# A change to a kernel

A Trainium2 kernel in raw Bass. Each change is traced through the code before it is run; then its result is given, and at the end why.

## The inputs

From the reference program:

~~~python
kernel_name = 'mk_gnn_ffn_d1_gnn_r8_4f9b85'
~~~

The reference program's inputs, by name, type and shape:

~~~text
x: float32 [6250, 256]
src: int32 [200000]
dst: int32 [200000]
L0_gnn_Wq: float32 [256, 256]
L0_gnn_bq: float32 [256]
L0_gnn_Wk: float32 [256, 256]
L0_gnn_bk: float32 [256]
L0_gnn_Wv: float32 [256, 256]
L0_gnn_bv: float32 [256]
L0_gnn_Wskip: float32 [256, 256]
L0_gnn_bskip: float32 [256]
L0_gnn_gamma: float32 [256]
L0_gnn_beta: float32 [256]
L0_ffn_W_gat: float32 [256, 16]
L0_ffn_att_src: float32 [4, 4]
L0_ffn_att_dst: float32 [4, 4]
L0_ffn_b_gat: float32 [16]
L0_ffn_ln_gamma: float32 [16]
L0_ffn_ln_beta: float32 [16]
L0_ffn_W1: float32 [4, 256, 512]
L0_ffn_b1: float32 [4, 512]
L0_ffn_W2: float32 [4, 512, 256]
L0_ffn_b2: float32 [4, 256]
L0_ffn_edge_index: int32 [2, 131072]
~~~

## The kernel

This version passes the check below. Parts that the changes do not touch are left out, as marked.

~~~python
from contextlib import ExitStack
import concourse.bass as bass
from concourse import mybir
F32 = mybir.dt.float32
I32 = mybir.dt.int32
BF16 = mybir.dt.bfloat16
F16 = mybir.dt.float16
ALU = mybir.AluOpType
ACT = mybir.ActivationFunctionType
AX = mybir.AxisListType
P = 128
N, D = 6250, 256
NW = -(-N // P)
NPAD = NW * P
TAIL = N - (NW - 1) * P
HEADS = 8
DH = D // HEADS
HW = DH + 1
E = 200000
G = 4
NG = -(-E // (G * P))
# ... lines 22 to 28 stand in the diff
TG = G * HEADS
BIG = float(2.0 ** 100)
SCALE = float(DH) ** -0.5
EPS = 1e-5
PAD_DST = 8192
RE = 131072
RH, NE = 4, 4
RD = RH * NE
RV = RD + RH
RT = RE // P
RG = 8
# ... lines 40 to 44 left out
CW = 7
NB = NW // CW
CN = CW * P
# ... lines 48 to 53 left out
def bc(ap, shape):
    return ap.broadcast_to(shape)
def edge_tables(nc, k, src, dst):
    with ExitStack() as ctx:
        sb = lambda n, s, d: ctx.enter_context(nc.sbuf_tensor(n, s, d))
# ... lines 59 to 75 left out
        bank = [ctx.enter_context(nc.psum_tensor(f"et{i}", [P, 512], F32)) for i in range(4)]
        padded, landed, dve, turned, evac, stored, made, mm = (
            nc.alloc_semaphore(n) for n in ("et_padded", "et_landed", "et_dve", "et_turned", "et_evacuated",
# ... lines 79 to 82 left out
        with nc.Block() as block:
            @block.sync
            def _(sp):
                for a, row in ((src, src_row), (dst, dst_row)):
                    sp.dma_start(row[:, 0:KROW - 1, :], a[0:e0].rearrange("(k r p) -> r k p", r=P, p=P)).then_inc(landed, 16)
                sp.wait_ge(padded, 2)
                for a, row in ((src, src_row), (dst, dst_row)):
                    sp.dma_start(row[0:full, KROW - 1, :], a[e0:e0 + full * P].rearrange("(r p) -> r p", p=P)).then_inc(landed, 16)
                    sp.dma_start(row[full:full + 1, KROW - 1, 0:rest], a[e0 + full * P:E].rearrange("(r p) -> r p", r=1)).then_inc(landed, 16)
                sp.wait_ge(dve, 6)
                for b in range(KROW):
                    sp.dma_start(k.reset_d[P * b:P * (b + 1), :, :], bc(reset_row[:, b:b + 1, :], [P, HEADS, P])).then_inc(stored, 16)
                sp.wait_ge(stored, 16 * KROW)
            @block.gpsimd
            def _(pool):
# ... lines 98 to 105 left out
                pool.iota(steps[:, :], [[1, NS]], base=0, channel_multiplier=0, allow_small_or_imprecise_dtypes=True).then_inc(made, 1)
                pool.wait_ge(made, 8)
                pool.affine_select(out=k.ident[:, :], in_=k.ident[:, :], compare_op=ALU.not_equal, fill=1.0,
                                   base=0, pattern=[[-1, P]], channel_multiplier=1).then_inc(made, 1)
            @block.vector
            def _(v):
                d = Count(dve)
                v.memset(src_row[:, KROW - 1, :], 0).then_inc(padded, 1)
                v.memset(dst_row[:, KROW - 1, :], PAD_DST).then_inc(padded, 1)
                v.wait_ge(landed, 96)
# ... lines 116 to 125 left out
                v.tensor_copy(k.ident_b[:, :], k.ident[:, :]).then_inc(made, 1)
                d.on(v.tensor_copy(ends[:, :], bc(k.ident[:, P - 1:P], [P, P])))
                for b in range(KROW):
                    n = min(P, NT - P * b)
                    at = slice(P * b, P * b + n)
                    ps = bank[b % 2]
                    v.wait_ge(turned, b + 1)
                    v.tensor_copy(k.src_i[:, at], ps[:, 0:n])
                    v.tensor_copy(k.dst_f[:, at], ps[:, P:P + n])
                    v.tensor_copy(k.last_b[:, at], ps[:, 2 * P:2 * P + n]).then_inc(evac, 1)
# ... lines 136 to 153 left out
            def _(pe):
                pe.wait_ge(made, 9)
                pe.wait_ge(dve, 7)
                for b in range(KROW):
                    if b >= 2:
                        pe.wait_ge(evac, b - 1)
                    for j, row in enumerate((srcf_row, dstf_row, last_row)):
                        t = pe.transpose(bank[b % 2][:, j * P:(j + 1) * P], row[:, b, :], k.ident[:, :])
                    t.then_inc(turned, 1)
                pe.wait_ge(evac, KROW)
                pe.wait_ge(dve, 8)
# ... lines 165 to 300 stand in the diff
    def __add__(self, n):
        return Step(self.base, self.offset + n)
    @property
    def v(self):
        return self.base * LOOP + self.offset
    @property
    def slot(self):
        return self.offset % LOOP
# ... lines 309 to 314 stand in the diff
        ps = lambda n, s, d: ctx.enter_context(nc.psum_tensor(n, s, d))
        KV = [sb(f"KV{i}", [P, G, 2 * D], F32) for i in range(LOOP)]
        idx = [sb(f"idx{i}", [P, G], I32) for i in range(LOOP)]
        off = [sb(f"off{i}", [P, G], F32) for i in range(LOOP)]
        square = sb("square", [P, G, P], BF16)
        oh = [sb(f"oh{i}", [P, G, P], BF16) for i in range(LOOP)]
# ... lines 321 to 326 stand in the diff
        seg_max = sb("seg_max", [P, G, HEADS], BF16)
        tile_max = sb("tile_max", [P, HEADS], F32)
        m_new = sb("m_new", [P, HEADS], BF16)
        m_fall = sb("m_fall", [P, HEADS], F32)
        fac = [sb(f"fac{i}", [P, HEADS], F32) for i in range(2)]
# ... lines 332 to 335 left out
        small_ps = ps("small_ps", [P, 4, P], F32)
        lgT_ps, runT_ps, ref_ps = small_ps[0:TG, 0, :], small_ps[:, 1, 0:TG], small_ps[:, 2, 0:TG]
        max_ps = ps("max_ps", [P, 512], F32)
        agg_ps = ps("agg_ps", [P, 512], F32)
        names = ("idx", "idx_seen", "off", "square", "oh", "turned", "ohT", "q", "prod", "lg", "lgT", "running", "small",
                 "seg_max", "max", "tile_max", "m_new", "m_fall", "m_all", "fac", "dl", "p", "msg", "oh32", "agg",
# ... lines 342 to 347 stand in the diff
            with eng.Fori(0, (RUN - 1) // LOOP) as j:
                for c in range(LOOP):
                    body(Step(j, c + 1), False)
        def load(eng, tab, s, hi):
            return eng.value_load(tab[0:1, bass.ds(s.v, 1)], min_val=0, max_val=hi)
        with nc.Block() as block:
            @block.gpsimd
            def _(pool):
                def gather(s, first):
                    if not first:
                        pool.wait_ge(ok["msg"], s.v - (LOOP - 1))
                    g = load(pool, k.g_tab, s, NT - G)
                    pool.tensor_copy(idx[s.slot][:, :], k.src_i[:, bass.ds(g, G)]).then_inc(ok["idx"], 1)
                    pool.wait_ge(ok["idx"], s.v + 1)
                    pool.sem_inc(ok["idx_seen"], 1)
                    for t in range(G):
                        pool.indirect_dma_start(out=KV[s.slot][:, t, :], out_offset=None, in_=k.kv_d,
                                                in_offset=bass.IndirectOffsetOnAxis(ap=idx[s.slot][:, t:t + 1], axis=0)
                                                ).then_inc(kv_landed[s.slot], 16)
                for i in range(LOOP):
                    gather(Step(0, i), True)
                with pool.Fori(1, LOADS // LOOP) as j:
                    for c in range(LOOP):
                        gather(Step(j, c), False)
                for s in kv_landed:
                    pool.wait_ge(s, 16 * G * (LOADS // LOOP))
            @block.sync
            def _(sp):
# ... lines 376 to 381 stand in the diff
                for i in range(LOOP):
                    resets(Step(0, i), True)
# ... lines 384 to 390 stand in the diff
                def offsets(s):
                    g = load(v, k.g_tab, s, NT - G)
                    v.tensor_scalar(off[s.slot][:, :], k.dst_f[:, bass.ds(g, G)], -1.0, k.wbase[:, bass.ds(s.v, 1)],
                                    ALU.mult, ALU.add).then_inc(ok["off"], 1)
                def product(s):
                    v.wait_ge(kv_landed[s.slot], (s.turn + 1) * (16 * G))
                    v.wait_ge(ok["q"], s.v + 1)
                    v.tensor_tensor(prod[:, :, :], KV[s.slot][:, :, 0:D], Q[s.offset % 2][:, :, :], ALU.mult).then_inc(ok["prod"], 1)
# ... lines 399 to 402 left out
                def scan(s):
                    v.wait_ge(ok["lgT"], s.v + 1)
                    v.wait_ge(reset_landed[s.slot], (s.turn + 1) * 16)
                    v.tensor_tensor_scan(running[:, :], reset[s.slot][:, :], lgT_ps, -BIG, ALU.add, ALU.max).then_inc(ok["running"], 1)
                def segment_max(s):
                    g = load(v, k.g_tab, s, NT - G)
                    v.wait_ge(ok["small"], s.v + 1)
                    v.scalar_tensor_tensor(out=seg_max[:, :, :], in0=bc(k.last_b[:, bass.ds(g, G)].unsqueeze(2), [P, G, HEADS]),
                                           scalar=1.0 / BIG, in1=runT_ps.rearrange("p (t h) -> p t h", h=HEADS),
                                           op0=ALU.mult, op1=ALU.mult).then_inc(ok["seg_max"], 1)
                def accumulate(s):
                    w = load(v, k.w_tab, s, NW - 1)
                    acc = k.acc[:, bass.ds(w, 1), :].rearrange("p a (h e) -> p (a h) e", e=HW)
                    v.wait_ge(ok["fac"], s.v + 1)
                    v.wait_ge(ok["acc"], s.v + 1)
                    v.tensor_tensor(acc, acc, bc(fac[s.offset % 2][:, :].unsqueeze(2), [P, HEADS, HW]), ALU.mult).then_inc(ok["scaled"], 1)
                    v.wait_ge(ok["agg"], s.v + 1)
                    v.wait_ge(ok["scaled"], s.v + 1)
                    v.tensor_tensor(acc, acc, agg_ps[:, 0:HEADS * HW].rearrange("p (h e) -> p h e", e=HW), ALU.add).then_inc(ok["acc"], 1)
                def body(s, first):
# ... lines 423 to 432 left out
                    v.tensor_tensor(m_fall[:, :], m_all, m_new[:, :], ALU.subtract).then_inc(ok["m_fall"], 1)
                    product(s + 2)
                    segment_max(s + 1)
                    v.wait_ge(ok["m_fall"], s.v + 1)
                    v.tensor_scalar(m_all, m_new[:, :], 1.0, None, ALU.mult).then_inc(ok["m_all"], 1)
                    v.wait_ge(ok["small"], s.v + 2)
                    v.tensor_tensor(dl[:, :], lg[s.slot][:, :], ref_ps, ALU.subtract).then_inc(ok["dl"], 1)
                    offsets(s + 4)
                    logits(s + 2)
                    if not first:
                        accumulate(s + (-1))
                    v.wait_ge(ok["p"], s.v + 1)
                    v.tensor_tensor(msg[:, :, :, 0:DH], KV[s.slot][:, :, D:2 * D].rearrange("p t (h d) -> p t h d", d=DH),
                                    bc(msg[:, :, :, DH:HW], [P, G, HEADS, DH]), ALU.mult).then_inc(ok["msg"], 1)
                for i in range(LOOP):
                    offsets(Step(0, i))
                v.memset(k.acc[:, :, :], 0.0).then_inc(ok["acc"], 1)
                v.memset(k.m_all[:, :, :], -BIG).then_inc(ok["cleared"], 1)
                product(Step(0, 0))
                logits(Step(0, 0))
                scan(Step(0, 0))
                segment_max(Step(0, 0))
                product(Step(0, 1))
                logits(Step(0, 1))
# ... lines 457 to 460 left out
            def _(act):
                def one_hot(s, first):
                    act.wait_ge(ok["off"], s.v + 1)
                    if not first:
                        act.wait_ge(ok["oh"], s.v)
                    for t in range(G):
                        q = act.activation(square[:, t, :], k.iota_b[:, :], ACT.Square, bias=off[s.slot][:, t:t + 1])
                    q.then_inc(ok["square"], 1)
                    act.wait_ge(ok["square"], s.v + 1)
                    act.activation(oh[s.slot][:, :, :], square[:, :, :], ACT.Relu, bias=k.one[:, :], scale=-1.0).then_inc(ok["oh"], 1)
                def turn_copy(s):
                    act.wait_ge(ok["turned"], s.v + 1)
                    act.copy(ohT[s.slot][:, :, :], ohT_ps[:, :, :]).then_inc(ok["ohT"], 1)
                def widen(s):
                    act.wait_ge(ok["oh"], s.v + 1)
                    act.copy(oh32[s.offset % 2][:, :, :], oh[s.slot][:, :, :]).then_inc(ok["oh32"], 1)
                def body(s, first):
                    act.wait_ge(ok["m_fall"], s.v + 1)
                    act.activation(fac[s.offset % 2][:, :], m_fall[:, :], ACT.Exp, scale=SCALE).then_inc(ok["fac"], 1)
                    act.wait_ge(ok["dl"], s.v + 1)
                    if not first:
                        act.wait_ge(ok["agg"], s.v)
                    act.activation(msg[:, :, :, DH:HW], dl[:, :].rearrange("p (t h a) -> p t h a", h=HEADS, a=1), ACT.Exp,
                                   scale=SCALE).then_inc(ok["p"], 1)
                    widen(s + 1)
                    one_hot(s + 4, False)
                    turn_copy(s + 4)
                for i in range(LOOP):
                    one_hot(Step(0, i), i == 0)
                    turn_copy(Step(0, i))
                widen(Step(0, 0))
                walk(act, body)
            @block.tensor
            def _(pe):
                def turn(s):
                    pe.wait_ge(ok["oh"], s.v + 1)
                    for t in range(G):
# ... lines 498 to 509 stand in the diff
                    pe.wait_ge(ok["lg"], s.v + 1)
                    pe.transpose(lgT_ps, lg[s.slot][:, :], k.ident[:, :]).then_inc(ok["lgT"], 1)
                def maxima(s):
                    g = load(pe, k.g_tab, s, NT - G)
                    pe.wait_ge(ok["seg_max"], s.v + 1)
                    for t in range(G):
                        at = max_ps[:, t * HEADS:(t + 1) * HEADS]
                        pe.matmul(at, k.ones_b[:, :], k.negbig[:, 0:HEADS], start=True, stop=False)
                        pe.matmul(at, oh[s.slot][:, t, :], bc(k.last_b[:, bass.ds(g + t, 1)], [P, HEADS]), start=False, stop=False)
                        m = pe.matmul(at, oh[s.slot][:, t, :], seg_max[:, t, :], start=False, stop=True)
                    m.then_inc(ok["max"], 1)
                def body(s, first):
                    pe.wait_ge(ok["m_new"], s.v + 1)
                    for t in range(G):
                        pe.matmul(ref_ps[:, t * HEADS:(t + 1) * HEADS], ohT[s.slot][:, t, :], m_new[:, :], start=True, stop=True)
                    pe.transpose(runT_ps, running[:, :], k.ident[0:TG, 0:TG]).then_inc(ok["small"], 1)
                    maxima(s + 1)
                    queries(s + 3)
                    turn(s + 4)
                    turn_logits(s + 2)
                    pe.wait_ge(ok["oh32"], s.v + 1)
                    pe.wait_ge(ok["msg"], s.v + 1)
                    for t in range(G):
                        m = pe.matmul(agg_ps[:, 0:HEADS * HW], oh32[s.offset % 2][:, t, :],
                                      msg[:, t, :, :].rearrange("p h e -> p (h e)"), start=(t == 0), stop=(t == G - 1))
                    m.then_inc(ok["agg"], 1)
                for i in range(LOOP):
                    if i:
                        pe.wait_ge(ok["ohT"], i)
                    turn(Step(0, i))
                queries(Step(0, 0))
                queries(Step(0, 1))
                turn_logits(Step(0, 0))
                pe.wait_ge(ok["running"], 1)
                pe.transpose(runT_ps, running[:, :], k.ident[0:TG, 0:TG]).then_inc(ok["small"], 1)
# ... lines 545 to 555 left out
class Chain:
    def __init__(self, eng, sem, turn, per_turn):
        self.eng, self.sem, self.base, self.n, self.per_turn = eng, sem, turn * per_turn, 0, per_turn
# ... lines 559 to 562 left out
    def wait(self):
        self.eng.wait_ge(self.sem, self.base + self.n)
    def done(self):
        assert self.n == self.per_turn, self.n
def node_update(nc, k, gamma, beta, w_gat):
    with ExitStack() as ctx:
        sb = lambda n, s, d: ctx.enter_context(nc.sbuf_tensor(n, s, d))
        ps = lambda n, s, d: ctx.enter_context(nc.psum_tensor(n, s, d))
        xs = [sb(f"nu_xs{i}", [P, CW, 3 * D], F32) for i in range(2)]
# ... lines 572 to 578 left out
        stats = sb("nu_stats", [P, CW, 6], F32)
        mv = sb("nu_mv", [P, CW, 2], F32)
        rstd = sb("nu_rstd", [P, CW], F32)
        eps = sb("nu_eps", [P, 1], F32)
        turn_ps = [ps(f"nu_turn{i}", [P, 4, P], F32) for i in range(4)]
        h_ps = [ps(f"nu_h{i}", [RD, 512], F32) for i in range(2)]
        const, ready, dve, s_stats, s_in, s_gelu, s_var, s_sqrt, turned, xt_ok, h_ok, h_read = (
            nc.alloc_semaphore(f"nu_{n}") for n in ("constants", "eps", "dve", "stats", "preact", "gelu", "variance", "sqrt", "turned", "xT", "h", "h_read"))
        landed = [nc.alloc_semaphore(f"nu_landed{i}") for i in range(2)]
        stored = [nc.alloc_semaphore(f"nu_stored{i}") for i in range(2)]
        half, K = NB // 2, 43
        HALFN = CN // 2
        parts = ((0, 4), (4, CW))
        with nc.Block() as block:
            @block.sync
            def _(sp):
                sp.dma_start(gam[:, :], bc(gamma.unsqueeze(0), [P, D])).then_inc(const, 16)
                sp.dma_start(bet[:, :], bc(beta.unsqueeze(0), [P, D])).then_inc(const, 16)
                sp.dma_start(wg[:, :, :], w_gat.rearrange("(c p) n -> p c n", p=P)).then_inc(const, 16)
                def load(i, s):
                    sp.dma_start(xs[s][:, :, :], k.xs_d[bass.ds(i * CN, CN), :].rearrange("(w p) f -> p w f", p=P)).then_inc(landed[s], 16)
                def turn(j, s, first, last):
                    i = j * 2 + s
                    sp.wait_ge(dve, (i + 1) * K)
                    sp.dma_start(k.x2_d[bass.ds(i * CN, CN), :].rearrange("(w p) f -> p w f", p=P), x2[s][:, :, :]).then_inc(stored[s], 16)
                    if not last:
                        load(i + 2, s)
# ... lines 606 to 618 left out
            def _(v):
                v.memset(eps[:, :], EPS).then_inc(ready, 1)
                v.wait_ge(const, 48)
                def normalise(ch, src, dst, nth):
# ... lines 623 to 635 left out
                def turn(j, s, first, last):
                    i = j * 2 + s
                    ch = Chain(v, dve, i, K)
                    acc = k.acc[:, bass.ds(i * CW, CW), :].rearrange("p w (h e) -> p w h e", e=HW)
# ... lines 640 to 672 left out
            def _(act):
# ... lines 674 to 677 left out
                def turn(j, s, first, last):
# ... lines 679 to 691 left out
            def _(pe):
                pe.wait_ge(const, 48)
                def turn(j, s, first, last):
# ... lines 695 to 710 left out
def route_tables(nc, k, edge_index, att_src, att_dst):
    with ExitStack() as ctx:
        sb = lambda n, s, d: ctx.enter_context(nc.sbuf_tensor(n, s, d))
# ... lines 714 to 725 left out
        landed, made, dve, turned, top_in, top_ok, tab, stored = (nc.alloc_semaphore(f"rt_{n}") for n in (
            "landed", "constants", "dve", "turned", "max_in", "max", "tables", "stored"))
        with nc.Block() as block:
            @block.sync
            def _(sp):
                sp.dma_start(ends[:, :, :], edge_index.rearrange("a (p c) -> p a c", p=P)).then_inc(landed, 16)
                for i, a in enumerate((att_src, att_dst)):
                    sp.dma_start(att[:, i, :], bc(a.rearrange("h e -> (h e)").unsqueeze(0), [P, RD])).then_inc(landed, 16)
                sp.wait_ge(tab, 1)
                sp.dma_start(k.src_tab_d.rearrange("(w p) f -> p w f", p=P), k.node_src[:, :, :]).then_inc(stored, 16)
                sp.dma_start(k.dst_tab_d.rearrange("(w p) f -> p w f", p=P), k.node_dst[:, :, :]).then_inc(stored, 16)
                sp.wait_ge(stored, 32)
            @block.gpsimd
            def _(pool):
                pool.iota(iota6[:, :], [[1, BLK]], base=0, channel_multiplier=0, allow_small_or_imprecise_dtypes=True).then_inc(made, 1)
                pool.iota(part[:, :], [[0, 1]], base=0, channel_multiplier=1, allow_small_or_imprecise_dtypes=True).then_inc(made, 1)
                pool.iota(k.iota_span[:, :], [[1, 3 * CH]], base=0, channel_multiplier=0, allow_small_or_imprecise_dtypes=True).then_inc(made, 1)
                pool.wait_ge(top_in, 1)
                pool.partition_all_reduce(top[:, 1, :], top[:, 0, :], P, bass.bass_isa.ReduceOp.max).then_inc(top_ok, 1)
            @block.tensor
            def _(pe):
                for w in range(NW):
                    t = pe.transpose(hn_ps[w // 32][:, w % 32, :], k.hT[:, w * P:(w + 1) * P], k.ident[0:RD, 0:RD])
                t.then_inc(turned, 1)
            @block.vector
            def _(v):
# ... lines 752 to 793 left out
def route_edges(nc, k):
    with ExitStack() as ctx:
        sb = lambda n, s, d: ctx.enter_context(nc.sbuf_tensor(n, s, d))
# ... lines 797 to 802 left out
        split = [sb(f"re_split{i}", [P, RG, RV], BF16) for i in range(3)]
# ... lines 804 to 806 left out
        acc = [ctx.enter_context(nc.psum_tensor(f"re_acc{i}", [P, 512], F32)) for i in range(3)]
        names = ("idx", "idx_seen", "dve", "ee", "spread", "column", "tile", "zero", "last")
        ok = {n: nc.alloc_semaphore(f"re_{n}") for n in names}
        landed = [nc.alloc_semaphore(f"re_landed{i}") for i in range(2)]
        K = 8
# ... lines 812 to 834 left out
            def _(act):
                def body(j, s, first):
                    i = j * 2 + s
                    act.wait_ge(ok["dve"], i * K + 3)
                    act.activation(val[:, :, RD:RV], e[2][:, :, :], ACT.Exp).then_inc(ok["ee"], 1)
                walk(act, body)
# ... lines 841 to 891 left out
                def body(j, s, first):
                    i = j * 2 + s
                    pe.wait_ge(ok["spread"], i + 1)
                    for t in range(RG):
                        pe.wait_ge(ok["column"], i * RG + t + 1)
                        for q in range(3):
                            for c in range(3):
                                m = pe.matmul(acc[c][0:BLK * RV, 0:CH], spread[s][q][:, t, :], col_oh[t][:, c * CH:(c + 1) * CH],
                                              start=False, stop=False)
                        m.then_inc(ok["tile"], 1)
# ... lines 902 to 905 left out
def route_gates(nc, k, b_gat, ln_gamma, ln_beta):
    with ExitStack() as ctx:
        sb = lambda n, s, d: ctx.enter_context(nc.sbuf_tensor(n, s, d))
# ... lines 909 to 917 left out
        eps = sb("rg_eps", [P, 1], F32)
        score = sb("rg_score", [P, NW, NE], F32)
        tri = sb("rg_tri", [P, NE, NE], F32)
        bank = [ctx.enter_context(nc.psum_tensor(f"rg_ps{i}", [P, 4, P], F32)) for i in range(3)]
        landed, dve, turned, evac, stored, back, a_in, a_ok = (nc.alloc_semaphore(f"rg_{n}") for n in (
            "landed", "dve", "turned", "evacuated", "stored", "back", "act_in", "act"))
        full = (SPAN // P) * P
        with nc.Block() as block:
            @block.sync
            def _(sp):
                for i, a in enumerate((b_gat, ln_gamma, ln_beta)):
                    sp.dma_start(con[:, i, :], bc(a.unsqueeze(0), [P, RD])).then_inc(landed, 16)
                sp.wait_ge(evac, 4)
                for a in range(BLK):
                    cols = slice(a * RV, (a + 1) * RV)
                    sp.dma_start(k.sums_d[a * SPAN:a * SPAN + full, :].rearrange("(k p) f -> p k f", p=P), turned_sb[:, 0:full // P, cols]).then_inc(stored, 16)
                    sp.dma_start(k.sums_d[a * SPAN + full:(a + 1) * SPAN, :], turned_sb[0:SPAN - full, full // P, cols]).then_inc(stored, 16)
                sp.wait_ge(stored, 32 * BLK)
                sp.dma_start(r[:, 0:NW - 1, :], k.sums_d[0:(NW - 1) * P, :].rearrange("(w p) f -> p w f", p=P)).then_inc(back, 16)
                sp.dma_start(r[0:TAIL, NW - 1, :], k.sums_d[(NW - 1) * P:N, :]).then_inc(back, 16)
            @block.tensor
            def _(pe):
                for b in range(nblk):
                    n = min(P, 3 * CH - b * P)
                    t = pe.transpose(bank[b // 4][0:n, b % 4, 0:BLK * RV], k.sums[:, b * P:b * P + n], k.ident[0:BLK * RV, 0:BLK * RV])
                t.then_inc(turned, 1)
            @block.scalar
            def _(act):
                def step(n, out, in_, f, **kw):
                    act.wait_ge(a_in, n)
                    act.activation(out, in_, f, **kw).then_inc(a_ok, 1)
                step(1, u4[:, :, :], t4[:, :, :], ACT.Exp)
                step(2, one[2][:, :, :], one[1][:, :, :], ACT.Sqrt, bias=eps[:, :])
                step(3, u4[:, :, :], t4[:, :, :], ACT.Exp)
            @block.vector
            def _(v):
# ... lines 954 to 1020 left out
def experts(nc, k, w1, b1, w2, b2, out):
    with ExitStack() as ctx:
        sb = lambda n, s, d: ctx.enter_context(nc.sbuf_tensor(n, s, d))
# ... lines 1024 to 1032 left out
        landed, h_ok, gelu, y_ok, added, biased = (nc.alloc_semaphore(f"ex_{n}") for n in ("landed", "h", "gelu", "y", "added", "biased"))
        x_in = [nc.alloc_semaphore(f"ex_x{i}") for i in range(2)]
        stored = [nc.alloc_semaphore(f"ex_stored{i}") for i in range(2)]
        half, HALFN = NB // 2, CN // 2
        HT = 2 * FT
        YT = CW
        with nc.Block() as block:
            @block.sync
            def _(sp):
# ... lines 1042 to 1045 left out
                def load(i, s):
                    sp.dma_start(o[s][:, :, :], k.x2_d[bass.ds(i * CN, CN), :].rearrange("(w p) f -> p w f", p=P)).then_inc(x_in[s], 16)
                def turn(j, s, load_next, last=False):
                    i = j * 2 + s
                    sp.wait_ge(added, (i + 1) * (NE * YT))
                    if last:
                        sp.dma_start(out[(NB - 1) * CN:(NW - 1) * P, :].rearrange("(w p) f -> p w f", p=P), o[s][:, 0:CW - 1, :]).then_inc(stored[s], 16)
                        sp.dma_start(out[(NW - 1) * P:N, :], o[s][0:TAIL, CW - 1, :]).then_inc(stored[s], 16)
                    else:
                        sp.dma_start(out[bass.ds(i * CN, CN), :].rearrange("(w p) f -> p w f", p=P), o[s][:, :, :]).then_inc(stored[s], 16)
                        if load_next:
                            sp.wait_ge(stored[s], (j + 1) * 16)
                            load(i + 2, s)
# ... lines 1059 to 1069 left out
            def _(pe):
# ... lines 1071 to 1082 left out
                def turn(j, s, first, last):
# ... lines 1084 to 1102 left out
            def _(act):
                act.wait_ge(landed, 64)
                def turn(j, s, first, last):
                    i = j * 2 + s
                    for e in range(NE):
# ... lines 1108 to 1110 left out
                        for n in range(HT):
                            f, q = n // 2, n % 2
                            act.wait_ge(h_ok, u * HT + n + 1)
                            act.activation(hid[e % 2][:, f, q * HALFN:(q + 1) * HALFN], h_ps[n % 4][:, 0:HALFN], ACT.Gelu,
                                           bias=b1_sb[:, e, f:f + 1]).then_inc(gelu, 1)
                pairs(act, half, turn)
            @block.vector
            def _(v):
                v.wait_ge(landed, 64)
                def turn(j, s, first, last):
# ... lines 1121 to 1123 left out
                    for e in range(NE):
                        if not (first and s == 0 and e == 0):
                            v.wait_ge(biased, (i * NE + e) * CW)
                        for w in range(CW):
                            v.scalar_tensor_tensor(out=o[s][:, w, :], in0=b2_sb[:, e, :], scalar=gate(w, e), in1=o[s][:, w, :],
                                                   op0=ALU.mult, op1=ALU.add).then_inc(biased, 1)
                    v.wait_ge(biased, (i + 1) * (NE * CW))
                    for e in range(NE):
                        for w in range(CW):
# ... lines 1133 to 1136 left out
                            v.scalar_tensor_tensor(out=o[s][:, w, :], in0=y_ps[n % 4][:, 0:D], scalar=gate(w, e), in1=o[s][:, w, :],
                                                   op0=ALU.mult, op1=ALU.add).then_inc(added, 1)
                pairs(v, half, turn)
class Store:
    pass
def graph_layers(nc, x, src, dst, Wq, bq, Wk, bk, Wv, bv, Wskip, bskip, gamma, beta,
                 W_gat, att_src, att_dst, b_gat, ln_gamma, ln_beta, W1, b1, W2, b2, edge_index, out):
    k = Store()
    dram = lambda n, s: nc.dram_tensor(n, s, F32).ap()
# ... lines 1146 to 1151 stand in the diff
    k.sums_d = dram("sums_d", (BLK * SPAN, RV))
    with ExitStack() as whole:
        sb = lambda ctx, n, s, d: ctx.enter_context(nc.sbuf_tensor(n, s, d))
        k.ident = sb(whole, "ident", [P, P], F32)
        k.gates = sb(whole, "gates", [P, NW, NE], F32)
        k.acc = sb(whole, "acc", [P, NW, HEADS * HW], F32)
        with ExitStack() as walk:
# ... lines 1159 to 1163 left out
            k.src_i = sb(walk, "src_i", [P, NT], I32)
            k.dst_f = sb(walk, "dst_f", [P, NT], F32)
            k.last_b = sb(walk, "last_b", [P, NT], BF16)
            k.wbase = sb(walk, "wbase", [P, NS], F32)
            k.w_tab = sb(walk, "w_tab", [1, NS], I32)
# ... lines 1169 to 1175 stand in the diff
        with ExitStack() as route:
            k.node_src = sb(route, "node_src", [P, NW, RV], F32)
            k.node_dst = sb(route, "node_dst", [P, NW, 2 * RH], F32)
            with ExitStack() as ctx:
                k.hT = sb(ctx, "hT", [RD, NPAD], F32)
# ... lines 1181 to 1206 left out
~~~

## The check

Each version is built for the chip and then run in the instruction-level simulator with its race detector on. The run must end, and the outputs must be finite and agree with the reference within bounds. A version can fail by a data race, a semaphore race, a deadlock, NaN or inf, wrong values, a read of memory that it has not written, or a refusal by the build. The simulator fills memory that was never written with NaN and refuses most reads of bytes that still belong to an earlier tile. The race detector takes semaphore waits and drains, with what follows from them, as order. Queue order serves between TensorE's matmuls and transposes, except in the row-tile case below; on another engine it does not order a compute instruction's write after an earlier compute instruction's read, whatever the distance. It also counts as data races, when nothing orders them, two engines on one PSUM bank and 32-partition quadrant, reads included; two matmuls from different row tiles of one tiling mode into one bank and quadrant; and two Pool instructions in which different Q7 cores both read or both write the same 16 partitions, the cores being counted from each operand's start partition. A wait on an engine's compute instruction covers its earlier compute instructions. Most reads of SBUF or PSUM bytes last written under another tensor's name are refused, padding included.

## Change 1, to the kernel above

~~~diff
--- before.py
+++ after.py
@@ -22,7 +22,7 @@
 NT = NG * G
 KROW = -(-NT // P)
 STEPS = NG + NW - 1
-LOOP = 4
+LOOP = 6
 RUN = 1 + LOOP * (-(-(STEPS - 1) // LOOP))
 LOADS = RUN + LOOP - 1
 NS = RUN + 2 * LOOP - 1
@@ -165,136 +165,6 @@
                 pe.matmul(bank[2][:, 0:NG], ends[:, :], k.dst_f[:, G - 1:NT:G], start=True, stop=True).then_inc(mm, 1)
                 pe.wait_ge(dve, 12)
                 pe.matmul(bank[3][:, 0:NS], ones[:, :], passed[:, :], start=True, stop=True).then_inc(mm, 1)
-def project(nc, k, x, wts, biases):
-    with ExitStack() as ctx:
-        sb = lambda n, s, d: ctx.enter_context(nc.sbuf_tensor(n, s, d))
-        x_sb = k.acc[:, :, 0:D]
-        stats = sb("stats", [P, NW, 6], F32)
-        mean_var = sb("mean_var", [P, NW, 2], F32)
-        rstd = sb("rstd", [P, NW], F32)
-        eps = sb("eps", [P, 1], F32)
-        w_sb = sb("w_sb", [P, 2, 4 * D], F32)
-        b_sb = sb("b_sb", [P, 4 * D], F32)
-        xs = [sb(f"xs{i}", [P, 2 * D], F32) for i in range(2)]
-        xt = [sb(f"xt{i}", [P, 2, P], F32) for i in range(2)]
-        kv = [sb(f"kv{i}", [P, 2 * D], F32) for i in range(2)]
-        qf = sb("qf", [P, D], F32)
-        resid = sb("resid", [P, D], F32)
-        xt_ps = ctx.enter_context(nc.psum_tensor("xt_ps", [P, 2, P], F32))
-        kv_ps = [ctx.enter_context(nc.psum_tensor(f"kv_ps{i}", [P, 512], F32)) for i in range(2)]
-        qs_ps = [ctx.enter_context(nc.psum_tensor(f"qs_ps{i}", [P, 512], F32)) for i in range(2)]
-        names = ("pr_landed", "pr_padded", "pr_stats", "pr_aggr", "pr_sqrt", "pr_rstd", "pr_xn", "pr_turned", "pr_xt",
-                 "pr_products", "pr_q", "pr_hi", "pr_resid", "pr_mid", "pr_kv", "pr_skip", "pr_xstored")
-        (landed, padded, s_stats, s_aggr, s_sqrt, s_rstd, xn_ok, turned, xt_ok, prod_ok, q_ok, hi_ok, resid_ok,
-         mid_ok, kv_ok, skip_ok, xstored) = (nc.alloc_semaphore(n) for n in names)
-        kv_stored = [nc.alloc_semaphore(f"pr_kv_stored{i}") for i in range(2)]
-        xs_stored = [nc.alloc_semaphore(f"pr_xs_stored{i}") for i in range(2)]
-        half = NW // 2
-        def windows(eng, body):
-            body(0, 0, True, False)
-            body(0, 1, True, False)
-            with eng.Fori(1, half) as j:
-                body(j, 0, False, False)
-                body(j, 1, False, False)
-            body(half, 0, False, True)
-        with nc.Block() as block:
-            @block.sync
-            def _(sp):
-                sp.wait_ge(padded, 1)
-                sp.dma_start(x_sb[:, 0:NW - 1, :], x[0:(NW - 1) * P, :].rearrange("(w p) f -> p w f", p=P)).then_inc(landed, 16)
-                sp.dma_start(x_sb[0:TAIL, NW - 1, :], x[(NW - 1) * P:N, :]).then_inc(landed, 16)
-                for i in range(4):
-                    sp.dma_start(w_sb[:, :, i * D:(i + 1) * D], wts[i].rearrange("(c p) n -> p c n", p=P)).then_inc(landed, 16)
-                    sp.dma_start(b_sb[:, i * D:(i + 1) * D], bc(biases[i].unsqueeze(0), [P, D])).then_inc(landed, 16)
-                sp.wait_ge(landed, 160)
-                sp.dma_start(k.xs_d[:, 2 * D:3 * D].rearrange("(w p) f -> p w f", p=P), x_sb[:, :, :]).then_inc(xstored, 16)
-                def store(j, s, first, last):
-                    i = j * 2 + s
-                    sp.wait_ge(kv_ok, i + 1)
-                    sp.dma_start(k.kv_d[bass.ds(i * P, P), :], kv[s][:, :]).then_inc(kv_stored[s], 16)
-                    sp.wait_ge(skip_ok, i + 1)
-                    sp.dma_start(k.xs_d[bass.ds(i * P, P), 0:2 * D], xs[s][:, :]).then_inc(xs_stored[s], 16)
-                windows(sp, store)
-                sp.wait_ge(xstored, 16)
-                for s in range(2):
-                    sp.wait_ge(kv_stored[s], 16 * (half + 1 - s))
-                    sp.wait_ge(xs_stored[s], 16 * (half + 1 - s))
-            @block.scalar
-            def _(act):
-                act.wait_ge(s_aggr, 1)
-                act.activation(rstd[:, :], mean_var[:, :, 1], ACT.Sqrt, bias=eps[:, :]).then_inc(s_sqrt, 1)
-                def copy(j, s, first, last):
-                    i = j * 2 + s
-                    act.wait_ge(turned, i + 1)
-                    if not first:
-                        act.wait_ge(prod_ok, i - 1)
-                    act.copy(xt[s][:, :, :], xt_ps[:, :, :]).then_inc(xt_ok, 1)
-                windows(act, copy)
-            @block.tensor
-            def _(pe):
-                pe.wait_ge(landed, 160)
-                def turn(i, s, first):
-                    pe.wait_ge(xn_ok, i + 1)
-                    if not first:
-                        pe.wait_ge(xt_ok, i)
-                    for c in range(2):
-                        t = pe.transpose(xt_ps[:, c, :], xs[s][:, c * P:(c + 1) * P], k.ident[:, :])
-                    t.then_inc(turned, 1)
-                def products(j, s, first, last):
-                    i = j * 2 + s
-                    if not last:
-                        turn(i + 1, 1 - s, False)
-                    pe.wait_ge(xt_ok, i + 1)
-                    if not first:
-                        pe.wait_ge(skip_ok, i - 1)
-                    for c in range(2):
-                        pe.matmul(kv_ps[s][:, :], xt[s][:, c, :], w_sb[:, c, 0:2 * D], start=(c == 0), stop=(c == 1))
-                    for c in range(2):
-                        m = pe.matmul(qs_ps[s][:, :], xt[s][:, c, :], w_sb[:, c, 2 * D:4 * D], start=(c == 0), stop=(c == 1))
-                    m.then_inc(prod_ok, 1)
-                turn(0, 0, True)
-                windows(pe, products)
-            @block.vector
-            def _(v):
-                v.memset(x_sb[:, NW - 1, :], 0.0).then_inc(padded, 1)
-                v.memset(eps[:, :], EPS)
-                v.wait_ge(landed, 160)
-                with v.Fori(0, NW) as i:
-                    v.bn_stats(stats[:, bass.ds(i, 1), :], x_sb[:, bass.ds(i, 1), :]).then_inc(s_stats, 1)
-                v.wait_ge(s_stats, NW)
-                for i in range(NW):
-                    a = v.bn_aggr(mean_var[:, i, :], stats[:, i, :])
-                a.then_inc(s_aggr, 1)
-                v.wait_ge(s_sqrt, 1)
-                v.reciprocal(rstd[:, :], rstd[:, :]).then_inc(s_rstd, 1)
-                v.wait_ge(s_rstd, 1)
-                def normalise(i, s, first):
-                    if not first:
-                        v.wait_ge(xs_stored[s], ((i - s) // 2) * 16 if isinstance(i, int) else (i - s) * 8)
-                    v.tensor_scalar(xs[s][:, 0:D], x_sb[:, bass.ds(i, 1), :].rearrange("p a f -> p (a f)"),
-                                    mean_var[:, bass.ds(i, 1), 0:1].rearrange("p a f -> p (a f)"), rstd[:, bass.ds(i, 1)],
-                                    ALU.subtract, ALU.mult).then_inc(xn_ok, 1)
-                def evacuate(j, s, first, last):
-                    i = j * 2 + s
-                    if not last:
-                        normalise(i + 1, 1 - s, first and s == 0)
-                    v.wait_ge(prod_ok, i + 1)
-                    if not first:
-                        v.wait_ge(kv_stored[s], j * 16)
-                    v.tensor_tensor(qf[:, :], qs_ps[s][:, 0:D], b_sb[:, 2 * D:3 * D], ALU.add).then_inc(q_ok, 1)
-                    v.tensor_tensor(kv[s][:, :], kv_ps[s][:, :], b_sb[:, 0:2 * D], ALU.add).then_inc(kv_ok, 1)
-                    v.wait_ge(q_ok, i + 1)
-                    q3 = k.q3[:, bass.ds(i, 1), :].rearrange("p a f -> p (a f)")
-                    v.tensor_scalar(q3[:, 0:D], qf[:, :], 1.0, None, ALU.mult).then_inc(hi_ok, 1)
-                    v.tensor_tensor(xs[s][:, D:2 * D], qs_ps[s][:, D:2 * D], b_sb[:, 3 * D:4 * D], ALU.add).then_inc(skip_ok, 1)
-                    v.wait_ge(hi_ok, i + 1)
-                    v.tensor_tensor(resid[:, :], qf[:, :], q3[:, 0:D], ALU.subtract).then_inc(resid_ok, 1)
-                    v.wait_ge(resid_ok, i + 1)
-                    v.tensor_scalar(q3[:, D:2 * D], resid[:, :], 1.0, None, ALU.mult).then_inc(mid_ok, 1)
-                    v.wait_ge(mid_ok, i + 1)
-                    v.tensor_tensor(q3[:, 2 * D:3 * D], resid[:, :], q3[:, D:2 * D], ALU.subtract)
-                normalise(0, 0, True)
-                windows(v, evacuate)
 class Step:
     def __init__(self, base, offset):
         self.base, self.offset = base, offset
@@ -309,6 +179,146 @@
     @property
     def turn(self):
         return self.base + self.offset // LOOP
+    def from_(self, n):
+        return self.v >= n if isinstance(self.base, int) else self.offset + LOOP >= n
+def project(nc, k, x, wts, biases):
+    with ExitStack() as ctx:
+        sb = lambda n, s, d: ctx.enter_context(nc.sbuf_tensor(n, s, d))
+        ps = lambda n, s, d: ctx.enter_context(nc.psum_tensor(n, s, d))
+        x_sb = k.acc[:, :, 0:D]
+        stats = sb("stats", [P, NW, 6], F32)
+        mean_var = sb("mean_var", [P, NW, 2], F32)
+        rstd = sb("rstd", [P, NW], F32)
+        eps = sb("eps", [P, 1], F32)
+        w_sb = sb("w_sb", [P, 2, 4 * D], F32)
+        b_sb = sb("b_sb", [P, 4 * D], F32)
+        xs = [sb(f"xs{i}", [P, 2 * D], F32) for i in range(LOOP)]
+        kv = [sb(f"kv{i}", [P, 2 * D], F32) for i in range(LOOP)]
+        q3 = [sb(f"pq3_{i}", [P, 3 * D], BF16) for i in range(LOOP)]
+        xt = [sb(f"xt{i}", [P, 2, P], F32) for i in range(2)]
+        qf = sb("qf", [P, D], F32)
+        resid = sb("resid", [P, D], F32)
+        xt_ps = [ps(f"xt_ps{i}", [P, 2, P], F32) for i in range(2)]
+        kv_ps = [ps(f"kv_ps{i}", [P, 512], F32) for i in range(2)]
+        qs_ps = [ps(f"qs_ps{i}", [P, 512], F32) for i in range(2)]
+        names = ("landed", "padded", "stats", "aggr", "sqrt", "rstd", "xn", "turned", "xt",
+                 "products", "q", "hi", "resid", "mid", "lo", "kv", "skip", "xstored")
+        ok = {n: nc.alloc_semaphore(f"pr_{n}") for n in names}
+        kv_stored, xs_stored, q3_stored = ([nc.alloc_semaphore(f"pr_{n}_stored{i}") for i in range(LOOP)] for n in ("kv", "xs", "q3"))
+        LAST = (NW - 1) // LOOP
+        def windows(eng, body):
+            for i in range(LOOP):
+                body(Step(0, i), False)
+            with eng.Fori(1, LAST) as j:
+                for c in range(LOOP):
+                    body(Step(j, c), False)
+            body(Step(LAST, 0), True)
+        with nc.Block() as block:
+            @block.sync
+            def _(sp):
+                sp.wait_ge(ok["padded"], 1)
+                sp.dma_start(x_sb[:, 0:NW - 1, :], x[0:(NW - 1) * P, :].rearrange("(w p) f -> p w f", p=P)).then_inc(ok["landed"], 16)
+                sp.dma_start(x_sb[0:TAIL, NW - 1, :], x[(NW - 1) * P:N, :]).then_inc(ok["landed"], 16)
+                for i in range(4):
+                    sp.dma_start(w_sb[:, :, i * D:(i + 1) * D], wts[i].rearrange("(c p) n -> p c n", p=P)).then_inc(ok["landed"], 16)
+                    sp.dma_start(b_sb[:, i * D:(i + 1) * D], bc(biases[i].unsqueeze(0), [P, D])).then_inc(ok["landed"], 16)
+                sp.wait_ge(ok["landed"], 160)
+                sp.dma_start(k.xs_d[:, 2 * D:3 * D].rearrange("(w p) f -> p w f", p=P), x_sb[:, :, :]).then_inc(ok["xstored"], 16)
+                def store(s, last):
+                    rows = bass.ds(s.v * P, P)
+                    sp.wait_ge(ok["kv"], s.v + 1)
+                    sp.dma_start(k.kv_d[rows, :], kv[s.slot][:, :]).then_inc(kv_stored[s.slot], 16)
+                    sp.wait_ge(ok["skip"], s.v + 1)
+                    sp.dma_start(k.xs_d[rows, 0:2 * D], xs[s.slot][:, :]).then_inc(xs_stored[s.slot], 16)
+                    sp.wait_ge(ok["lo"], s.v + 1)
+                    sp.dma_start(k.q3_d[rows, :], q3[s.slot][:, :]).then_inc(q3_stored[s.slot], 16)
+                windows(sp, store)
+                sp.wait_ge(ok["xstored"], 16)
+                for i in range(LOOP):
+                    for stored in (kv_stored, xs_stored, q3_stored):
+                        sp.wait_ge(stored[i], 16 * (LAST + (i == 0)))
+            @block.scalar
+            def _(act):
+                act.wait_ge(ok["aggr"], 1)
+                act.activation(rstd[:, :], mean_var[:, :, 1], ACT.Sqrt, bias=eps[:, :]).then_inc(ok["sqrt"], 1)
+                def copy(s, last):
+                    act.wait_ge(ok["turned"], s.v + 1)
+                    if s.from_(2):
+                        act.wait_ge(ok["products"], s.v - 1)
+                    act.copy(xt[s.offset % 2][:, :, :], xt_ps[s.offset % 2][:, :, :]).then_inc(ok["xt"], 1)
+                windows(act, copy)
+            @block.tensor
+            def _(pe):
+                pe.wait_ge(ok["landed"], 160)
+                def turn(s):
+                    pe.wait_ge(ok["xn"], s.v + 1)
+                    if s.from_(2):
+                        pe.wait_ge(ok["xt"], s.v - 1)
+                    for c in range(2):
+                        t = pe.transpose(xt_ps[s.offset % 2][:, c, :], xs[s.slot][:, c * P:(c + 1) * P], k.ident[:, :])
+                    t.then_inc(ok["turned"], 1)
+                def products(s, last):
+                    if not last:
+                        turn(s + 1)
+                    p = s.offset % 2
+                    pe.wait_ge(ok["xt"], s.v + 1)
+                    if s.from_(2):
+                        pe.wait_ge(ok["skip"], s.v - 1)
+                    for bank, at in ((kv_ps[p], 0), (qs_ps[p], 2 * D)):
+                        for c in range(2):
+                            m = pe.matmul(bank[:, :], xt[p][:, c, :], w_sb[:, c, at:at + 2 * D], start=(c == 0), stop=(c == 1))
+                    m.then_inc(ok["products"], 1)
+                turn(Step(0, 0))
+                windows(pe, products)
+            @block.vector
+            def _(v):
+                v.memset(x_sb[:, NW - 1, :], 0.0).then_inc(ok["padded"], 1)
+                v.memset(eps[:, :], EPS)
+                v.wait_ge(ok["landed"], 160)
+                with v.Fori(0, NW) as i:
+                    v.bn_stats(stats[:, bass.ds(i, 1), :], x_sb[:, bass.ds(i, 1), :]).then_inc(ok["stats"], 1)
+                v.wait_ge(ok["stats"], NW)
+                for i in range(NW):
+                    a = v.bn_aggr(mean_var[:, i, :], stats[:, i, :])
+                a.then_inc(ok["aggr"], 1)
+                v.wait_ge(ok["sqrt"], 1)
+                v.reciprocal(rstd[:, :], rstd[:, :]).then_inc(ok["rstd"], 1)
+                v.wait_ge(ok["rstd"], 1)
+                def normalise(s):
+                    if s.from_(LOOP):
+                        v.wait_ge(xs_stored[s.slot], s.turn * 16)
+                    v.tensor_scalar(xs[s.slot][:, 0:D], x_sb[:, bass.ds(s.v, 1), :].rearrange("p a f -> p (a f)"),
+                                    mean_var[:, bass.ds(s.v, 1), 0:1].rearrange("p a f -> p (a f)"), rstd[:, bass.ds(s.v, 1)],
+                                    ALU.subtract, ALU.mult).then_inc(ok["xn"], 1)
+                def evacuate(s, last):
+                    p, split = s.offset % 2, q3[s.slot]
+                    v.wait_ge(ok["products"], s.v + 1)
+                    if s.from_(LOOP):
+                        v.wait_ge(kv_stored[s.slot], s.turn * 16)
+                        v.wait_ge(q3_stored[s.slot], s.turn * 16)
+                    v.tensor_tensor(qf[:, :], qs_ps[p][:, 0:D], b_sb[:, 2 * D:3 * D], ALU.add).then_inc(ok["q"], 1)
+                    v.tensor_tensor(kv[s.slot][:, :], kv_ps[p][:, :], b_sb[:, 0:2 * D], ALU.add).then_inc(ok["kv"], 1)
+                    v.wait_ge(ok["q"], s.v + 1)
+                    v.tensor_copy(split[:, 0:D], qf[:, :]).then_inc(ok["hi"], 1)
+                    v.tensor_tensor(xs[s.slot][:, D:2 * D], qs_ps[p][:, D:2 * D], b_sb[:, 3 * D:4 * D], ALU.add).then_inc(ok["skip"], 1)
+                    v.wait_ge(ok["hi"], s.v + 1)
+                    v.tensor_tensor(resid[:, :], qf[:, :], split[:, 0:D], ALU.subtract).then_inc(ok["resid"], 1)
+                    if not last:
+                        normalise(s + 2)
+                    v.wait_ge(ok["resid"], s.v + 1)
+                    v.tensor_copy(split[:, D:2 * D], resid[:, :]).then_inc(ok["mid"], 1)
+                    v.wait_ge(ok["mid"], s.v + 1)
+                    v.tensor_tensor(split[:, 2 * D:3 * D], resid[:, :], split[:, D:2 * D], ALU.subtract).then_inc(ok["lo"], 1)
+                normalise(Step(0, 0))
+                normalise(Step(0, 1))
+                for i in range(LOOP):
+                    evacuate(Step(0, i), False)
+                with v.Fori(1, LAST - 1) as j:
+                    for c in range(LOOP):
+                        evacuate(Step(j, c), False)
+                for c in range(LOOP):
+                    evacuate(Step(LAST - 1, c), c == LOOP - 1)
+                evacuate(Step(LAST, 0), True)
 def attend(nc, k):
     with ExitStack() as ctx:
         sb = lambda n, s, d: ctx.enter_context(nc.sbuf_tensor(n, s, d))
@@ -321,6 +331,7 @@
         ohT = [sb(f"ohT{i}", [P, G, P], BF16) for i in range(LOOP)]
         oh32 = [sb(f"oh32_{i}", [P, G, P], F32) for i in range(2)]
         reset = [sb(f"reset{i}", [TG, P], F32) for i in range(LOOP)]
+        q3 = [sb(f"q3_{i}", [P, 3 * D], BF16) for i in range(LOOP)]
         prod = sb("prod", [P, G, D], F32)
         lg = [sb(f"lg{i}", [P, TG], F32) for i in range(LOOP)]
         running = sb("running", [TG, P], F32)
@@ -342,6 +353,7 @@
                  "scaled", "acc", "cleared")
         ok = {n: nc.alloc_semaphore(f"at_{n}") for n in names}
         kv_landed = [nc.alloc_semaphore(f"at_kv_landed{i}") for i in range(LOOP)]
+        q3_landed = [nc.alloc_semaphore(f"at_q3_landed{i}") for i in range(LOOP)]
         reset_landed = [nc.alloc_semaphore(f"at_reset_landed{i}") for i in range(LOOP)]
         def walk(eng, body):
             body(Step(0, 0), True)
@@ -376,6 +388,8 @@
                 def resets(s, first):
                     if not first:
                         sp.wait_ge(ok["running"], s.v - (LOOP - 1))
+                    w = load(sp, k.w_tab, s, NW - 1)
+                    sp.dma_start(q3[s.slot][:, :], k.q3_d[bass.ds(w * P, P), :]).then_inc(q3_landed[s.slot], 16)
                     g = load(sp, k.g_tab, s, NT - G)
                     sp.dma_start(reset[s.slot][:, :], k.reset_d[bass.ds(g, G), :, :].rearrange("t h p -> (t h) p")
                                  ).then_inc(reset_landed[s.slot], 16)
@@ -384,7 +398,7 @@
                 with sp.Fori(1, LOADS // LOOP) as j:
                     for c in range(LOOP):
                         resets(Step(j, c), False)
-                for s in reset_landed:
+                for s in reset_landed + q3_landed:
                     sp.wait_ge(s, 16 * (LOADS // LOOP))
             @block.vector
             def _(v):
@@ -498,12 +512,12 @@
                         m = pe.transpose(ohT_ps[:, t, :], oh[s.slot][:, t, :], k.ident_b[:, :])
                     m.then_inc(ok["turned"], 1)
                 def queries(s):
-                    w = load(pe, k.w_tab, s, NW - 1)
+                    pe.wait_ge(q3_landed[s.slot], (s.turn + 1) * 16)
                     pe.wait_ge(ok["ohT"], s.v + 1)
                     for t in range(G):
                         for c in range(3):
                             m = pe.matmul(Q[s.offset % 2][:, t, :], ohT[s.slot][:, t, :],
-                                          k.q3[:, bass.ds(w, 1), c * D:(c + 1) * D].rearrange("p a f -> p (a f)"),
+                                          q3[s.slot][:, c * D:(c + 1) * D],
                                           start=(c == 0), stop=(c == 2))
                     m.then_inc(ok["q"], 1)
                 def turn_logits(s):
@@ -1146,6 +1160,7 @@
     k.reset_d = dram("reset_d", (KROW * P, HEADS, P))
     k.kv_d = dram("kv_d", (NPAD, 2 * D))
     k.xs_d = dram("xs_d", (NPAD, 3 * D))
+    k.q3_d = nc.dram_tensor("q3_d", (NPAD, 3 * D), BF16).ap()
     k.x2_d = dram("x2_d", (NPAD, D))
     k.src_tab_d = dram("src_tab_d", (NPAD, RV))
     k.dst_tab_d = dram("dst_tab_d", (NPAD, 2 * RH))
@@ -1169,7 +1184,6 @@
             k.g_tab = sb(walk, "g_tab", [1, NS], I32)
             k.m_all = sb(walk, "m_all", [P, NW, HEADS], F32)
             edge_tables(nc, k, src, dst)
-            k.q3 = sb(walk, "q3", [P, NW, 3 * D], BF16)
             project(nc, k, x, (Wk, Wv, Wq, Wskip), (bk, bv, bq, bskip))
             attend(nc, k)
         k.xT = sb(whole, "xT", [P, 2, NPAD], F32)
~~~

### Trace

Step 1. Hunks in order.
- `LOOP = 4` to `6`: changes RUN, NS, every `% LOOP` slot and every `range(LOOP)` prologue.
- The old `project` is removed.
- `from_` is added to Step, with a new `project`: `xs`, `kv`, `q3` of LOOP slots, two `xt_ps`, and semaphores `lo` and `q3_stored`.
- attend: six `q3` tiles [P, 768] BF16 and six `q3_landed`.
- `resets` also loads `q3[s.slot]` from `k.q3_d`; the final waits are extended.
- `queries` reads `q3[s.slot]` after `q3_landed`.
- `k.q3_d` in DRAM is added; SBUF `k.q3` is removed.

Step 2. Sizes. NW = 49, NG = 391, NT = 1564, STEPS = 439. RUN = 1 + 6*73 = 439, LOADS = 444 = 6*74, NS = 450. `bank[3][:, 0:NS]` has 450 fp32 columns, below 512. The walk covers v = 0, then 1 to 438; the furthest table read, s + 4, is 442 < 450. SBUF: 49*768*2 = 75,264 bytes per partition leave. attend gains two KV slots (16,384), six q3 (9,216) and about 5.5 KB of smaller tiles, so space is not tight. project gains 16,384 + 9,216 plus small pieces, also less than what left.

Step 3. New project, trips. LAST = 8. `windows` covers 0..5, 6..47 and 48. The vector side covers 0..5, 6..41, 42..47 and 48; `c == LOOP - 1` is true at 47, so `normalise(49)` is skipped and 46 normalises 48. All engines see 49 windows.

Step 4. Can `normalise` hang or overwrite? evacuate(4) calls normalise(6): slot 0, turn 1, wait `xs_stored[0]` >= 16. SP issues that store after `kv` >= 1 and `skip` >= 1, both long posted. In the loop, Step(j,5)+2 has offset 7, slot 1, turn j+1, and waits 16(j+1), which is the number of stores made for slot 1 through window 6j+1. The count fits.

Step 5. Does single-buffered `resid` get rewritten while the `lo` instruction reads it? The next write comes after `v.wait_ge(ok["q"], s.v + 1)` and the `hi` wait; q(s+1) is issued after lo(s), and a wait on an engine's compute instruction covers its earlier compute instructions. `qf` is rewritten only after the `resid` wait for its last reader. Ordered.

Step 6. PSUM in project. PE overwrites `xt_ps[p]` after `xt` >= s.v-1, so copy(s-2) is done. `kv_ps`/`qs_ps` are overwritten after `skip` >= s.v-1, and skip follows the kv read. `xt[p]` is rewritten after `products` >= s.v-1. Open point: the two `xt_ps` are 1 KiB each. If they shared a bank, PE on one beside ACT on the other would collide; the allocator's padding for plain PSUM tensors is not printed, so nothing rests on this.

Step 7. q3 in attend. SP reloads slot s after `running` >= s.v-5, so scan(s-6) is done; that scan follows lgT, lg, prod and q of s-6, thus queries(s-6) has read the slot. `q3_d` was fully stored, since project ends with `stored[i]` waits of 16*9 for slot 0 and 16*8 for the others, matching 9 and 8 stores. BF16 to BF16 DMA is no cast, so SP may issue it. Each slot takes 74 loads, equal to `LOADS // LOOP`.

Step 8. LOOP in the rest of attend. The prologues are `for i in range(LOOP): offsets(Step(0, i))`, likewise `one_hot`/`turn_copy` on ACT and `turn` on PE. Bodies use fixed `offsets(s + 4)`, `one_hot(s + 4, False)`, `turn_copy(s + 4)`, `turn(s + 4)`. With LOOP = 4 the prologue did 0..3 and body(0) did 4. Now the prologue does 0..5 and body(0) does 4 again. Is this harmless repetition, or does it break the counts?

Step 9. Counts. After the prologue `off`, `oh`, `turned` and `ohT` are each 6. Body v adds one to each, giving v + 7, while it handles step v + 4, whose waits ask v + 5. Every wait is therefore two short. Example: at body(2), one_hot(6) waits `off` >= 7. That is met by body(0)'s repeated offsets(4); offsets(6), which writes `off[0]`, is increment 9. ACT may read `off[0]` beside or before its write. ACT's other body(2) waits are `m_fall` >= 3 and `dl` >= 3, and in DVE's body `dl` precedes `offsets(s + 4)`, so neither orders it.

Step 10. The same for PSUM in body(0). PE's turn(4) waits only `oh` >= 5 and writes `ohT_ps`. ACT's prologue `turn_copy(5)` reads `ohT_ps` after `turned` >= 6. PE's preceding `queries(s + 3)` waits `ohT` >= 4, covering turn_copy(3) only. Its other printed waits there are `m_new` and `seg_max`, which come from DVE, and `q3_landed`, which SP's load posts; before that point DVE waits on nothing ACT posts after turn_copy(5) in the printed lines. PE write and ACT read of one bank are not ordered. DVE lines 423 to 432 are omitted, but step 9's race concerns lines printed after them.

Step 11. `square` as well: one_hot(4) in body(0) waits `oh` >= 4, although the Relu of step 5 (increment 6) is the last reader. Same-engine write after read on ACT has no order for the detector. This one lies wholly within printed ACT lines, as `m_fall` and `dl` are DVE posts and need no sixth `oh`... except through PE: turn(5) waits `oh` >= 6, then queries(0), `q`, product, `m_fall`. That chain orders body(0)'s case, and steps 9 and 10 stand without it. For one_hot(7) at body 3, `oh` >= 7 is met by the first body increment while the Relu of step 6 is increment 9; no printed wait covers it.

Step 12. Deadlock? The excess counts only loosen waits; each increment expected is still posted. The gather wait `msg` >= s.v-5 matches six KV slots. No cycle appears.

Step 13. Weighing. project and the q3 streaming look sound. The fixed lookahead of 4 against prologues of length 6 makes waits two increments too weak, exposing `off`, `square` and `ohT_ps`. Wrong values might follow too, but the race detector should report the unordered accesses first. The forecast is a data race in attend.

Verdict before the run: it fails with a data race (chance of passing: 4 in 100).

### Result

The version failed with a data race.

~~~text
RaceCondition: Single-core race (core 0)
READ(off4) without proper synchronization with prior op WRITE(off4) which is DVE instruction #576, but this READ is only synchronized with DVE instructions through #575.
Prior Instruction I-2200 : DVE TensorScalarPtr out=[dt.float32@off4_set:[[4, 128], [1, 4]]] in=[dt.float32@dst_f_set:R[DVE_tmp_2203][[1564, 128], [1, 4]], -1, dt.float32@wbase_set+4:[[450, 128], [1, 1]]] op0=AluOpType.mult reverse0=False op1=AluOpType.add reverse1=False apply_transpose=False is_tensor_scalar_addr=False is_scalar_tensor_tensor=False is_tensor_tensor_scan=False negate_second_output=False  update:S[at_off]++1
Current Instruction I-2924 : ACT Activation wait:S[at_oh]>=4 out=[dt.bfloat16@square_set:[[512, 128], [1, 128]]] in=[dt.bfloat16@iota_b_set:[[128, 128], [1, 128]], dt.float32@off4_set:[[4, 128], [1, 1]], 1, 0] func=ActivationFunctionType.Square 
~~~

## Trying a fix

Step 9 found it: DVE #576 (I-2200) is body(0)'s repeated `offsets(4)`, just after `dl` (likely #575), while ACT I-2924, `one_hot(4)`, reads `off4` on the prologue's count. The four `s + 4` calls must become `s + LOOP`, matching prologues and slots, as before the change.

~~~diff
--- before.py
+++ after.py
@@ -452,5 +452,5 @@
                     v.wait_ge(ok["small"], s.v + 2)
                     v.tensor_tensor(dl[:, :], lg[s.slot][:, :], ref_ps, ALU.subtract).then_inc(ok["dl"], 1)
-                    offsets(s + 4)
+                    offsets(s + LOOP)
                     logits(s + 2)
                     if not first:
@@ -498,6 +498,6 @@
                                    scale=SCALE).then_inc(ok["p"], 1)
                     widen(s + 1)
-                    one_hot(s + 4, False)
-                    turn_copy(s + 4)
+                    one_hot(s + LOOP, False)
+                    turn_copy(s + LOOP)
                 for i in range(LOOP):
                     one_hot(Step(0, i), i == 0)
@@ -540,5 +540,5 @@
                     maxima(s + 1)
                     queries(s + 3)
-                    turn(s + 4)
+                    turn(s + LOOP)
                     turn_logits(s + 2)
                     pe.wait_ge(ok["oh32"], s.v + 1)
~~~

After the six prologue steps, body v now produces step v + 6, and its waits for v + 7 equal the counts posted. Slot reuse distance again equals `LOOP`, as in the passing kernel, so the old chains protect `off`, `oh`, `ohT`, `square` and `ohT_ps`. The furthest table read is 444, below `NS` = 450. What remains is a fixed count of 4 in a left-out line, or a fault later in the walk that the first race hid; neither looks probable. Chance of passing: 87 in 100.

The patched version passed the check.

The run confirms the cause and the four-call patch as a whole; no call was tested alone, and the patched version was not run on a chip. It cures the fault: each step is again made only once, and no extra wait is added. Nothing of the change is given up. Shortening the three printed prologues to four steps is another place to mend, by the printed code. The pass also covers the left-out lines, where the forecast looked for a fixed 4.

## Why change 1 failed

The deciding rule comes from the code: a wait for a count of n + 1 covers step n only if the post of step n is among the first n + 1 increments. Before the change `LOOP` was itself 4, so prologue and lookahead met at the seam and each wait covered its own producer.

A chip could be harmed. The repeated `offsets(4)` writes into `off4` the values it already holds, but from body(2) `one_hot(6)` may read `off0` before `offsets(6)` writes it (not run). The engines run unsynchronised without semaphores, as the overview page of the Trainium skill states.

The trace in hindsight. Steps 8 and 9 decided it. Step 9's example was body(2) on `off[0]`; the reported pair is the same miscount, met earlier, in body(0). Step 9's list of ACT's other waits in body(2) is incomplete: it leaves out, among others, `agg` >= 2. That wait reaches DVE's body(1) only, so it does not order `offsets(6)` either.

Step 2 is false in "the furthest table read, s + 4, is 442": `gather` and `resets` load `g_tab` up to 443, still below 450. In the patched version `offsets(s + LOOP)` reads up to 444.

Steps 10 and 11 named the same count fault on `ohT_ps` and `square`. No run reported those two, and step 10 leaned on DVE lines that are not printed. The patched version removes the miscount for both.

The pass also settles, for the simulator, step 6's doubt about two 1 KiB `xt_ps` tiles, and the space, `project` and q3 streaming checks.

To carry over. When a ring-depth constant changes, look for literal lookaheads in the loop bodies that equalled it. Recount each semaphore at the seam between prologue and body, because a step made twice leaves the later waits on the semaphores it posts too weak.
